# A change to a kernel

A Trainium2 kernel in raw Bass. Each change is traced through the code before it is run; then its result is given, and at the end why.

## The inputs

From the reference program:

~~~python
kernel_name = 'mk_decoder_postln_d1_seqx_r4_87b41d'
~~~

The reference program's inputs, by name, type and shape:

~~~text
x: float32 [32, 128, 256]
ctx_1024: float32 [32, 128, 256]
L0_attn_qkv_weights: float32 [256, 768]
L0_xattn_Wq: float32 [256, 256]
L0_xattn_Wk: float32 [256, 256]
L0_xattn_Wv: float32 [256, 256]
L0_ffn_gate_w: float32 [256, 8]
L0_ffn_gate_b: float32 [8]
L0_ffn_sw1: float32 [1, 256, 512]
L0_ffn_sb1: float32 [1, 512]
L0_ffn_sw2: float32 [1, 256, 256]
L0_ffn_sb2: float32 [1, 256]
L0_ffn_rw1: float32 [8, 256, 512]
L0_ffn_rb1: float32 [8, 512]
L0_ffn_rw2: float32 [8, 256, 256]
L0_ffn_rb2: float32 [8, 256]
~~~

## The kernel

This version passes the check below. Parts that the changes do not touch are left out, as marked.

~~~python
from contextlib import ExitStack
import numpy as np
import concourse.bass as bass
from concourse import mybir
F32 = mybir.dt.float32
BF16 = mybir.dt.bfloat16
U32 = mybir.dt.uint32
I32 = mybir.dt.int32
ALU = mybir.AluOpType
ACT = mybir.ActivationFunctionType
AX_X = mybir.AxisListType.X
P = 128
B, S, D = 32, 128, 256
DC = D // P
H, DH = 16, 16
NU = S // DH
GB = P // DH
NG = B // GB
NE, TOPK, FFN = 8, 2, 256
VW = 32
CG = P // VW
BANK = 512
REGION = B * S + P
TILES = B * S * TOPK // P + NE - 1
IDLE_ROW = NE * REGION
IDLE = TILES - B * S * TOPK // P
XROWS = IDLE_ROW + IDLE * P
PACKET = D + 1
PADDING = B * S * TOPK
QB = 4
# ... lines 31 to 34 left out
assert S == P and GB * DH == P and H * DH == D
def shape_tables():
    i = np.arange(P)
    ident = np.eye(P, dtype=np.float32)
    causal = np.where(i[None, :] <= i[:, None], 0.0, NEG_INF).astype(np.float32)
    diff = (i[None, :] - i[:, None]).astype(np.float64)
    decay = np.where(diff >= 0, GAMMA ** np.maximum(diff, 0), 0.0).astype(np.float32)
    half = D // 2
    pos = i.astype(np.float32)
    scale_vec = (np.arange(0, D, 2, dtype=np.float32) + np.float32(0.4 * D)) / np.float32(1.4 * D)
    scale = scale_vec[:, None] ** (pos / np.float32(SCALE_BASE))[None, :]
    freqs = (1.0 / THETA ** (np.arange(half, dtype=np.float32) / half)).astype(np.float32)
    angle = freqs[:, None] * pos[None, :]
    cos, sin = np.cos(angle), np.sin(angle)
    kc, ks, qc, qs = cos / scale, sin / scale, cos * scale, sin * scale
    rot_cos = np.concatenate([kc, kc, qc, qc], 1)
    rot_sin = np.concatenate([ks, -ks, qs, -qs], 1)
    f32 = np.concatenate([ident, decay, rot_cos, rot_sin,
                          np.tile(np.arange(NE), (P, 1)), np.tile(np.arange(NE) * REGION, (P, 1)),
                          i[:, None], np.tile((np.arange(NE)[None, :] <= np.arange(NE)[:, None]).reshape(-1), (P, 1)),
                          np.tile(np.arange(TILES), (P, 1)), np.tile(np.arange(TILES) * P, (P, 1)),
                          ((np.arange(B)[None, :, None] * S + i[:, None, None]) * TOPK
                           + np.arange(TOPK)[None, None, :]).reshape(P, B * TOPK), PADDING + i[:, None]], 1)
    before = (i[:, None] < i[None, :]).astype(np.float32)
    bf = np.concatenate([ident, causal, before, np.ones((P, P))], 1)
    return np.ascontiguousarray(f32, np.float32), np.ascontiguousarray(bf, np.float32)
def at(k, s, lag):
# ... lines 62 to 75 stand in the diff
        sent = nc.dram_tensor("sent", (XROWS, PACKET), F32).ap()
        back = nc.dram_tensor("back", (PADDING + TILES * P, D), F32).ap()
        ps = ctx.enter_context(nc.psum_tensor("ps", [P, 8, BANK], F32))
        SCORE = [ps[:, 0, :], ps[:, 1, :]]
        PROBT = ps[:, 2, :]
        HEADS = ps[:, 3, :].rearrange("p (h v) -> p h v", v=VW)
        HEADS_T = ps[:, 4, :].rearrange("p (x t) -> p x t", t=P)
        QV = ps[:, 5, :]
        YX = ps[:, 5, 0:D]
        XV = ps[:, 6, 0:D]
        SCX = ps[:, 6, 0:P]
        KQ = ps[:, 6:8, :].rearrange("p b c -> p (b c)")[:, D:3 * D].rearrange("p (r t) -> p r t", t=P)
        TR = ps[:, 7, D:2 * D]
        GATE = ps[:, 7, 0:3 * NE]
        tf = sb("tf", [P, 10 * P + 2 * NE + 1 + NE * NE + 2 * TILES + B * TOPK + 1])
        ident = tf[:, 0:P]
# ... lines 92 to 112 left out
        attn_only = sb("attn_only", [P, BH + BY])
        taken = [0]
        def take(*dims):
            lo, names = taken[0], "abcd"[:len(dims)]
            taken[0] += int(np.prod(dims))
            assert taken[0] <= BH + BY
            return attn_only[:, lo:taken[0]].rearrange(f"p ({' '.join(names)}) -> p {' '.join(names)}",
                                                       **dict(zip(names, dims)))
        wqkv_sb = take(DC, 3 * D)
        xT = take(2, DC, P)
        kp = take(2, 2, 2 * DH, NU)
        qT = take(2, DC, P)
        FREE_EARLY = taken[0] // (2 * FFN)
        xwq_sb = take(DC, D)
        xwk_sb = take(DC, D)
# ... lines 128 to 134 stand in the diff
        gate_b_sb = sb("gate_b_sb", [P, 3 * NE])
        sw1_sb = sb("sw1_sb", [P, DC, 2 * FFN])
        sw2_sb = sb("sw2_sb", [P, FFN // P, D])
        sb1_sb = sb("sb1_sb", [P, 2 * FFN // P])
        sb2_sb = sb("sb2_sb", [P, D])
        first_use = sb("first_use", [P, 6 * GB * D])
        def part(n, *dims):
# ... lines 142 to 148 stand in the diff
        assert RW1 + NE * FFN // P * D <= 6 * GB * D
        va = sb("va", [P, 2, H, VW])
        nmax = sb("nmax", [P, 2, H])
        prob = sb("prob", [P, 2, H, P])
# ... lines 153 to 161 stand in the diff
        mv1 = sb("mv1", [P, 2, 2])
        rstd1 = sb("rstd1", [P, 2, 1])
        x1 = sb("x1", [P, 2, D])
        x1T = sb("x1T", [P, 2, DC, P])
        xv = sb("xv", [P, 2, D])
        products = sb("products", [P, 2, 2, 4, P])
        ra, rb = products[:, 0, :, :, :], products[:, 1, :, :, :]
        rot = sb("rot", [P, 2, 4, P])
        scx = sb("scx", [P, 2, P])
        res2 = sb("res2", [P, 2, D])
        bn2 = sb("bn2", [P, 2, 6])
        mv2 = sb("mv2", [P, 2, 2])
        rstd2 = sb("rstd2", [P, 2, 1])
        x2 = sb("x2", [P, 2, D])
# ... lines 176 to 214 left out
        x2T4 = prob[:, 0, :, :].rearrange("p h t -> p (h t)").rearrange("p (r b c t) -> p r b c t", r=2, b=QB, c=DC)
        x2n = prob[:, 1, :, :].rearrange("p h t -> p (h t)").rearrange("p (r b d) -> p r b d", r=2, b=QB)
        ssil = pT[:, :, :, :].rearrange("p (r f) n t -> p r f (n t)", r=2)
        sgh = products[:, :, :, :, :].rearrange("p r f n t -> p r f (n t)")
        ya = first_use[:, 4096:6144].rearrange("p (r b d) -> p r b d", r=2, b=QB)
        yb = first_use[:, 6144:8192].rearrange("p (r b d) -> p r b d", r=2, b=QB)
        got = first_use[:, 8192:12288].rearrange("p (r b j d) -> p r b j d", r=2, b=QB, j=TOPK)
        yc = sb("yc", [P, 2, QB, D])
        y3 = sb("y3", [P, 2, QB, D])
        cw4 = sb("cw4", [P, 2, QB, TOPK])
        bn3 = sb("bn3", [P, 2, QB, 6])
        mv3 = sb("mv3", [P, 2, QB, 2])
        var3 = sb("var3", [P, 2, QB])
        rstd3 = sb("rstd3", [P, 2, QB])
        shift3 = sb("shift3", [P, 2, QB])
        ident_in = sem("ident_in")
        tables_in = sem("tables_in")
# ... lines 232 to 247 stand in the diff
        kp_in = [sem("kp_in0"), sem("kp_in1")]
        qv_made = sem("qv_made")
        q_set = sem("q_set")
        v_set = sem("v_set")
        scored = sem("scored")
        maxed = sem("maxed")
        expd = sem("expd")
        p_turned = sem("p_turned")
        pT_set = sem("pT_set")
        oT_set = sem("oT_set")
        heads_turned = sem("heads_turned")
        heads_made = sem("heads_made")
        den_set = sem("den_set")
        att_set = sem("att_set")
        res1_set = sem("res1_set")
# ... lines 263 to 267 left out
        xkv_made = sem("xkv_made")
# ... lines 269 to 271 left out
        rot_q = sem("rot_q")
# ... lines 273 to 351 left out
                for k in range(first, end):
                    for s in range(2):
                        step(k, s, lambda lag: 0 <= 2 * k + s - lag < B)
            peeled(-LOAD_AHEAD // 2, FIRST_K)
            with eng.Fori(FIRST_K, END_K) as k:
                for s in range(2):
                    step(k, s, lambda lag: True)
            peeled(END_K, (B + LAST_LAG + 1) // 2)
        def after(eng, what, count):
            if not isinstance(count, int) or count > 0:
                eng.wait_ge(what, count)
        def kk_of(g):
            return first_use[:, g * GB * D:(g + 1) * GB * D]
        def rows_done(count):
# ... lines 366 to 381 stand in the diff
                eng.dma_start(sb1_sb[:, :], sb1[0].rearrange("(c p) -> p c", p=P), allow_slow_non_contiguous=True).then_inc(small_in, 16)
                eng.dma_start(sb2_sb[:, :], sb2.broadcast_to([P, D])).then_inc(small_in, 16)
                eng.dma_start(tf[:, P:], table_f32[:, P:]).then_inc(tables_in, 16)
                eng.dma_start(tb[:, :], table_bf16).then_inc(tables_in, 16)
                for w, src in ((xwq_sb, xwq), (xwk_sb, xwk), (xwv_sb, xwv)):
                    eng.dma_start(w[:, :, :], src.rearrange("(c p) n -> p c n", p=P)).then_inc(xw_in, 16)
            def store_k(g):
# ... lines 389 to 407 stand in the diff
                    eng.dma_start(rb_h[:, e * 2 * FFN:(e + 1) * 2 * FFN], rb1[e:e + 1, :].broadcast_to([P, 2 * FFN])
                                  ).then_inc(rb_in, 16)
            def load_turned(q, r):
                eng.dma_start(x2T4[:, r, :, :, :], x2T_dram[bass.ds(q * QB, QB)].rearrange("b p c t -> p b c t")
                              ).then_inc(x2T4_in[r], 16)
            def load_rows(q, r):
                eng.dma_start(x2n[:, r, :, :], x2_dram[bass.ds(q * QB, QB)].rearrange("b p d -> p b d")
                              ).then_inc(x2n_in[r], 16)
            def step(k, s, live):
                if live(-2):
# ... lines 418 to 424 stand in the diff
                    after(eng, scored, (t - 1) * 4)
                    if isinstance(t, int) and t < 2:
                        eng.wait_ge(consts_set, 2)
                    for j in range(GB):
                        lo = 16 * j
                        eng.dma_start(kp[lo:lo + DH, r, j % 2, :, :].rearrange("p a u -> p (a u)"),
                                      k_dram[t, :, j, :]).then_inc(kp_in[r], 16)
# ... lines 432 to 438 stand in the diff
                        eng.dma_start(sw1_sb[:, :, :], sw1[0].rearrange("(c p) n -> p c n", p=P)).then_inc(ffn_in, 16)
                        eng.dma_start(sw2_sb[:, :, :], sw2[0].rearrange("(c p) n -> p c n", p=P)).then_inc(ffn_in, 16)
                    for e in range(2 * (2 * k + s - 2), 2 * (2 * k + s - 1)):
                        lo = e * DC * 2 * FFN
                        eng.dma_start(rw1_sb[:, lo:lo + DC * 2 * FFN].rearrange("p (c n) -> p c n", c=DC),
                                      rw1[e].rearrange("(c p) n -> p c n", p=P)).then_inc(ffn_in, 16)
                        lo = e * FFN // P * D
                        eng.dma_start(rw2_sb[:, lo:lo + FFN // P * D].rearrange("p (c n) -> p c n", c=FFN // P),
                                      rw2[e].rearrange("(c p) n -> p c n", p=P)).then_inc(ffn_in, 16)
# ... lines 448 to 455 stand in the diff
                    after(eng, res1_set, t - 1)
                    eng.dma_start(xn[:, r, :], x[t]).then_inc(xn_in[r], 16)
                if isinstance(k, int) and 2 * k + s == B:
                    eng.wait_ge(qv_made, B)
                    eng.wait_ge(scored, 4 * B)
                    load_rb_h(0, FREE_EARLY)
                if live(4):
                    kk_, r = at(k, s, 4)
                    t = kk_ * 2 + r
                    eng.wait_ge(x2b_set, t + 1)
                    eng.dma_start(x2_dram[t], x2b[:, r, :]).then_inc(x2_stored[r], 16)
                    eng.wait_ge(x2T_set, t + 1)
                    eng.dma_start(x2T_dram[t], x2T[:, r, :, :]).then_inc(x2T_stored[r], 16)
                if isinstance(k, int) and 2 * k + s == B:
# ... lines 470 to 474 left out
                if isinstance(k, int) and 2 * k + s == B + 1:
# ... lines 476 to 478 left out
                    eng.dma_start(rb_y, rb2.rearrange("(o e) n -> o (e n)", o=1).broadcast_to([P, BY])).then_inc(rb_in, 16)
# ... lines 480 to 544 left out
        def _(eng):
# ... lines 546 to 550 left out
            eng.memset(va[:, :, :, DH:DH + 1], 1.0)
            eng.memset(kp[:, :, :, :, :], 0.0).then_inc(consts_set, 1)
            eng.wait_ge(consts_set, 2)
            def step(k, s, live):
# ... lines 555 to 560 left out
                k2, r2 = at(k, s, 2)
                t2 = k2 * 2 + r2
                if live(2):
                    eng.wait_ge(mv1_set, 2 * t2 + 2)
                    eng.tensor_tensor(rstd1[:, r2, :], mv1[:, r2, 1:2], neg_half[:, 0:1], ALU.pow).then_inc(rstd1_set, 1)
                    turn_into(t2, r2, 0, rot_k)
                if live(4):
                    kk_, r = at(k, s, 4)
# ... lines 569 to 574 left out
                if live(3):
                    kk_, r = at(k, s, 3)
# ... lines 577 to 579 left out
                if live(6):
                    kk_, r = at(k, s, 6)
                    eng.wait_ge(pos_set, kk_ * 2 + r + 1)
                if live(2):
                    turn_into(t2, r2, 2, rot_q)
# ... lines 585 to 588 left out
                if live(6):
                    kk_, r = at(k, s, 6)
# ... lines 591 to 614 left out
                for n in range(4):
                    product(4 * k + n, n % 2)
                    send_back((n - 2) % 4)
            for i in range(TILES // 4 * 4, TILES):
                product(i, i % 2)
                send_back((i - 2) % 4)
            for i in range(TILES - 2, TILES):
                eng.wait_ge(yg_set, i + 1)
                eng.wait_ge(packet_row, i + 1)
                send_back(i % 4)
            def root(q, r):
                eng.wait_ge(mv3_set, (q + 1) * (QB + 1))
                eng.tensor_tensor(rstd3[:, r, :], var3[:, r, :], neg_half[:, :], ALU.pow).then_inc(rstd3_set, 1)
            with eng.Fori(0, NQ // 2) as k:
                for r in range(2):
# ... lines 630 to 665 stand in the diff
            eng.wait_ge(small_in, 64)
            eng.wait_ge(consts_set, 2)
            def project(k, s, lag):
                kk_, r = at(k, s, lag)
                t = kk_ * 2 + r
                eng.wait_ge(xT_in[r], kk_ * 16 + 16)
                after(eng, res2_set, t - 3)
                after(eng, q_set, t)
                after(eng, v_set, t)
                for m in range(DC):
                    for c in range(DC):
                        eng.matmul(QV[:, m * P:(m + 1) * P], wqkv_sb[:, c, m * P:(m + 1) * P], xT[:, r, c, :],
                                   start=(c == 0), stop=(c == DC - 1))
                for c in range(DC):
                    mm = eng.matmul(QV[:, D:2 * D], xT[:, r, c, :], wqkv_sb[:, c, 2 * D:3 * D],
                                    start=(c == 0), stop=(c == DC - 1))
                mm.then_inc(qv_made, 1)
            def scores(k, s, u):
                kk_, r = at(k, s, 0)
# ... lines 685 to 693 left out
                for c in range(2):
                    for e in range(2):
                        n = 2 * c + e
                        mm = eng.matmul(bank[:, n * P:(n + 1) * P].rearrange("p (d u) -> p d u", u=NU),
                                        qT[32 * u:32 * u + 32, r, c, :],
                                        kp[32 * u:32 * u + 32, r, e, c * DH:(c + 1) * DH, :],
                                        start=False, stop=(n == 3), skip_group_check=True)
                mm.then_inc(scored, 1)
            def turn_probs(k, s, u):
                kk_, r = at(k, s, 1)
# ... lines 704 to 706 left out
                for n in range(4):
                    mm = eng.transpose(PROBT[:, n * P:(n + 1) * P], prob[:, r, 4 * u + n, :], ident)
                mm.then_inc(p_turned, 1)
            def weigh(k, s, u0):
                kk_, r = at(k, s, 1)
# ... lines 712 to 716 left out
                for c in range(2):
                    for u in (u0, u0 + 1):
                        for e in range(2):
                            h = 8 * c + 2 * u + e
                            lo = h % CG * VW
                            mm = eng.matmul(HEADS_T[lo:lo + VW, h // CG, :], va[:, r, h, :], pT[:, u, 2 * c + e, :],
                                            start=True, stop=True)
                mm.then_inc(heads_made, 1)
            def shared_half(r, f, half, bank0=0):
                cols = half * FFN + f * P
                for c in range(DC):
                    mm = eng.matmul(ps[:, bank0 + 2 * f + half, :].rearrange("p (b t) -> p b t", b=QB),
                                    sw1_sb[:, c, cols:cols + P], x2T4[:, r, :, c, :],
                                    start=(c == 0), stop=(c == DC - 1))
                if half == 1:
                    mm.then_inc(shid_made, 1)
            def shared(q, k, r, bank0=0):
                eng.wait_ge(x2T4_in[r], k * 16 + 16)
                for f in range(FFN // P):
                    after(eng, sgh_set, (q - 1) * 2 + f + 1 if not isinstance(q, int) or q >= 2 else 0)
                    for half in range(2):
                        shared_half(r, f, half, bank0)
# ... lines 739 to 752 left out
            def step(k, s, live):
                n = 2 * k + s
                k2, r2 = at(k, s, 2)
                t2 = k2 * 2 + r2
                k3, r3 = at(k, s, 3)
                t3 = k3 * 2 + r3
                k4, r4 = at(k, s, 4)
                t4 = k4 * 2 + r4
                if isinstance(k, int) and n == 0:
                    eng.wait_ge(kk_set, 4 * NG)
                if live(0):
                    scores(k, s, 0)
                if live(1):
                    turn_probs(k, s, 0)
                if live(2):
                    eng.wait_ge(oT_set, t2 + 1)
                    after(eng, att_set, t2)
# ... lines 770 to 784 stand in the diff
                    for c in range(DC):
                        mm = eng.transpose(TR[:, c * P:(c + 1) * P], x2[:, r4, c * P:(c + 1) * P], ident)
                    mm.then_inc(x2_turned, 1)
                if live(3):
                    eng.wait_ge(rot_set, 4 * t3 + 4)
                    eng.wait_ge(xv_set, t3 + 1)
                    for m in range(2):
                        mm = eng.matmul(SCX, rot[:, r3, m, :], rot[:, r3, 2 + m, :], start=(m == 0), stop=(m == 1))
                    mm.then_inc(scx_made, 1)
                if live(0):
                    scores(k, s, 1)
# ... lines 796 to 802 stand in the diff
                            eng.matmul(KQ[:, m, :], xwk_sb[:, c, m:D:2], cT[:, r2, c, :],
                                       start=(c == 0), stop=(c == DC - 1))
                    for c in range(DC):
                        mm = eng.matmul(XV, cT[:, r2, c, :], xwv_sb[:, c, :], start=(c == 0), stop=(c == DC - 1))
                    mm.then_inc(xkv_made, 1)
                if live(1):
                    weigh(k, s, 0)
                if live(0):
                    scores(k, s, 2)
                if live(1):
                    turn_probs(k, s, 2)
                if live(3):
                    eng.wait_ge(scx_set, t3 + 1)
                    eng.wait_ge(q_set, rows_done(t3 + 4))
                    eng.wait_ge(v_set, rows_done(t3 + 4))
                    eng.matmul(YX, scx[:, r3, :], xv[:, r3, :], start=True, stop=True).then_inc(yx_made, 1)
# ... lines 819 to 826 stand in the diff
                        k5, r5 = at(k, s, 5)
                        eng.wait_ge(picks_set, k5 * 2 + r5 + 1)
                        after(eng, gc_set, n - 4)
                    if live(2):
                        for c in range(DC):
                            mm = eng.transpose(TR[:, c * P:(c + 1) * P], x1[:, r2, c * P:(c + 1) * P], ident)
                    if live(4):
                        for c in range(DC):
                            mm = eng.matmul(GATE[:, 0:NE], x2T[:, r4, c, :], gate_w_sb[:, c, :], start=(c == 0), stop=(c == DC - 1))
                    if live(5):
                        eng.matmul(GATE[:, NE:2 * NE], before_bf, picks[:, r5, :], start=True, stop=True)
                        mm = eng.matmul(GATE[:, 2 * NE:3 * NE], ones_bf, picks[:, r5, :], start=True, stop=True)
                    mm.then_inc(mid_made, 1)
                if isinstance(k, int):
# ... lines 841 to 849 left out
                if live(2):
                    eng.wait_ge(x1T_set, t2 + 1)
                    after(eng, gc_set, n - 3)
                    for m in range(2):
                        for c in range(DC):
                            mm = eng.matmul(KQ[:, 2 + m, :], xwq_sb[:, c, m:D:2], x1T[:, r2, c, :],
                                            start=(c == 0), stop=(c == DC - 1))
                    mm.then_inc(xq_made, 1)
# ... lines 858 to 862 left out
            XGT = ps[:, 2, 0:D]
            GHT = ps[:, 3, 0:FFN]
            def turn_x(i, slot, loads):
                eng.wait_ge(xg_in[slot], loads * 16)
                after(eng, xgT_set, i)
                for c in range(DC):
                    mm = eng.transpose(XGT[:, c * P:(c + 1) * P], xg[:, slot, c * P:(c + 1) * P], ident)
                mm.then_inc(xg_turned, 1)
            def turn_h(i, r):
                eng.wait_ge(gh_set, i + 1)
                after(eng, ghT_set, i)
                for c in range(FFN // P):
                    mm = eng.transpose(GHT[:, c * P:(c + 1) * P], gate_h[:, r, c * P:(c + 1) * P], ident)
                mm.then_inc(gh_turned, 1)
            def hidden(i, r, e):
                eng.wait_ge(xgT_set, i + 1)
                after(eng, hid_set, i - 1)
                for c in range(DC):
                    mm = eng.matmul(ps[:, r, :], xgT[:, r, c, :],
                                    rw1_sb[:, bass.ds(e * (DC * 2 * FFN) + c * 2 * FFN, 2 * FFN)],
                                    start=(c == 0), stop=(c == DC - 1))
                mm.then_inc(hid_made, 1)
            def result(i, r, e):
# ... lines 886 to 889 left out
                for c in range(FFN // P):
                    mm = eng.matmul(ps[:, 4 + r, 0:D], ghT[:, r, c, :],
                                    rw2_sb[:, bass.ds(e * (FFN // P * D) + c * D, D)],
                                    start=(c == 0), stop=(c == FFN // P - 1))
                mm.then_inc(yg_made, 1)
# ... lines 895 to 920 left out
            def output(q, r, b):
                for c in range(FFN // P):
                    mm = eng.matmul(ps[:, 4 + b, 0:D], sgh[:, r, c, b * P:(b + 1) * P], sw2_sb[:, c, :],
                                    start=(c == 0), stop=(c == FFN // P - 1))
                mm.then_inc(sy_made, 1)
# ... lines 926 to 935 left out
            turn_h(TILES - 1, (TILES - 1) % 2)
            output(0, 0, 3)
            result(TILES - 1, (TILES - 1) % 2, before)
            eng.wait_ge(yg_set, TILES - 1)
            output(0, 0, 1)
            eng.wait_ge(yg_set, TILES)
            output(0, 0, 0)
            for r in range(2):
                shared(2 + r, 1, r)
                outputs(1 + r, 1 - r)
            with eng.Fori(2, NQ // 2) as k:
                for r in range(2):
                    shared(2 * k + r, k, r)
                    outputs(2 * k + r - 1, 1 - r)
# ... lines 950 to 961 stand in the diff
                eng.wait_ge(maxed, t * 4 + u + 1)
                after(eng, p_turned, (t - 2) * 4 + u + 1)
                for n in range(4):
                    ins = eng.activation(prob[:, r, 4 * u + n, :], SCORE[u % 2][:, n * P:(n + 1) * P], ACT.Exp,
                                         bias=nmax[:, r, 4 * u + n:4 * u + n + 1])
                ins.then_inc(expd, 1)
            def out_probs(k, s, u):
                kk_, r = at(k, s, 1)
                t = kk_ * 2 + r
                eng.wait_ge(p_turned, t * 4 + u + 1)
                after(eng, heads_made, 2 * t - 1 + u // 2)
                eng.copy(pT[:, u, :, :].rearrange("p n t -> p (n t)"), PROBT).then_inc(pT_set, 1)
            def step(k, s, live):
                n = 2 * k + s
                kp_, rp = at(k, s, -1)
                tp = kp_ * 2 + rp
                k1, r1 = at(k, s, 1)
                t1 = k1 * 2 + r1
                k2, r2 = at(k, s, 2)
                t2 = k2 * 2 + r2
                k4, r4 = at(k, s, 4)
                t4 = k4 * 2 + r4
                if live(1):
                    out_probs(k, s, 0)
                if live(0):
                    exps(k, s, 0)
                if live(4):
                    eng.wait_ge(x2_turned, t4 + 1)
# ... lines 990 to 999 stand in the diff
                    exps(k, s, 1)
                if live(2):
                    eng.wait_ge(xkv_made, t2 + 1)
                    after(eng, yx_made, t2 - 1)
                    eng.copy(xv[:, r2, :], XV).then_inc(xv_set, 1)
                if live(1):
                    out_probs(k, s, 2)
                if live(0):
                    exps(k, s, 2)
                if live(2):
                    eng.wait_ge(mid_made, t2 + 1)
                    after(eng, xq_made, t2 - 1)
                    eng.copy(x1T[:, r2, :, :].rearrange("p c t -> p (c t)"), TR).then_inc(x1T_set, 1)
                if live(1):
# ... lines 1014 to 1020 left out
                if live(-1):
                    eng.wait_ge(qv_made, tp + 1)
                    after(eng, scored, (tp - 1) * 4)
                    eng.mul(qT[:, rp, :, :].rearrange("p c t -> p (c t)"), QV[:, 0:D], 1.0 / np.sqrt(DH)).then_inc(q_set, 1)
# ... lines 1025 to 1027 left out
                    eng.copy(va[:, rp, :, 0:DH], QV[:, D:2 * D].rearrange("p (h d) -> p h d", d=DH)).then_inc(v_set, 1)
                if live(1):
                    eng.wait_ge(heads_made, 2 * t1 + 2)
                    after(eng, heads_turned, t1)
                    eng.copy(oT[:, :, :].rearrange("p x t -> p (x t)"), ps[:, 4, :]).then_inc(oT_set, 1)
            phases(eng, step)
            def shared(q, r, bank0=0, chunks=range(FFN // P)):
                for f in chunks:
                    eng.wait_ge(shid_made, 2 * q + f + 1)
                    after(eng, sgh_set, (q - 2) * 2 + f + 1)
                    eng.activation(ssil[:, r, f, :], ps[:, bank0 + 2 * f, :], ACT.Silu, bias=sb1_sb[:, f:f + 1]).then_inc(ssil_set, 1)
# ... lines 1039 to 1054 left out
            def out_x(i, r):
                eng.wait_ge(xg_turned, i + 1)
                after(eng, hid_made, i - 1)
                eng.copy(xgT[:, r, :, :].rearrange("p c t -> p (c t)"), ps[:, 2, 0:D]).then_inc(xgT_set, 1)
            def out_h(i, r):
                eng.wait_ge(gh_turned, i + 1)
                after(eng, yg_made, i - 1)
                eng.copy(ghT[:, r, :, :].rearrange("p c t -> p (c t)"), ps[:, 3, 0:FFN]).then_inc(ghT_set, 1)
# ... lines 1063 to 1083 left out
                after(eng, out_stored[r], k * 16)
                for b in range(QB):
                    eng.activation(y3[:, r, b, :], yc[:, r, b, :], ACT.Identity, bias=shift3[:, r, b:b + 1],
                                   scale=rstd3[:, r, b:b + 1]).then_inc(y3_set, 1)
            def gate_and_finish(q, k, r):
                shared(q + 2, r, chunks=[0])
                finish(q, k, r)
                shared(q + 2, r, chunks=[1])
            for r in range(2):
                shared(2 + r, r)
                finish(r, 0, r)
            with eng.Fori(1, NQ // 2 - 1) as k:
                for r in range(2):
                    gate_and_finish(2 * k + r, k, r)
            for r in range(2):
# ... lines 1099 to 1117 stand in the diff
                                    ps[:, 4 + j, :].rearrange("p (u a) -> p u a", u=2)).then_inc(kk_set, 1)
            eng.wait_ge(tables_in, 32)
            eng.wait_ge(consts_set, 2)
            eng.tensor_copy(base[:, :], region_rows).then_inc(base_set, 1)
            eng.tensor_scalar(zeros[:, D:PACKET], padding_row, 0.0, None, ALU.add).then_inc(zeros_set, 1)
            def maxes(k, s, u):
                kk_, r = at(k, s, 0)
                t = kk_ * 2 + r
                eng.wait_ge(scored, t * 4 + u + 1)
                after(eng, expd, (t - 2) * 4 + u + 1)
                eng.tensor_reduce(nmax[:, r, 4 * u:4 * u + 4], SCORE[u % 2].rearrange("p (h j) -> p h j", j=P),
                                  AX_X, ALU.max, negate=True).then_inc(maxed, 1)
            def stats(t, r, res, bn, res_set, bn_set):
                eng.wait_ge(res_set, t + 1)
                eng.bn_stats(bn[:, r, :], res[:, r, :]).then_inc(bn_set, 1)
# ... lines 1133 to 1136 left out
            def step(k, s, live):
                n = 2 * k + s
                k2, r2 = at(k, s, 2)
                t2 = k2 * 2 + r2
                k3, r3 = at(k, s, 3)
                t3 = k3 * 2 + r3
                k5, r5 = at(k, s, 5)
                t5 = k5 * 2 + r5
                k6, r6 = at(k, s, 6)
# ... lines 1146 to 1176 left out
                if live(2):
                    eng.wait_ge(heads_turned, t2 + 1)
                    eng.reciprocal(rden[:, r2, :], HEADS[:, :, DH]).then_inc(den_set, 1)
                    eng.wait_ge(den_set, t2 + 1)
                    eng.tensor_tensor(att[:, r2, :].rearrange("p (h d) -> p h d", d=DH), HEADS[:, :, 0:DH],
                                      rden[:, r2, :].unsqueeze(2).broadcast_to([P, H, DH]), ALU.mult).then_inc(att_set, 1)
                    eng.wait_ge(att_set, t2 + 1)
                    eng.wait_ge(xn_in[r2], k2 * 16 + 16)
                    after(eng, x1_set, t2 - 1)
                    eng.tensor_tensor(res1[:, r2, :], att[:, r2, :], xn[:, r2, :], ALU.add).then_inc(res1_set, 1)
                    stats(t2, r2, res1, bn1, res1_set, bn1_set)
                    eng.wait_ge(bn1_set, t2 + 1)
                if live(0):
                    maxes(k, s, 1)
                if live(2):
                    moments(t2, r2, bn1, mv1, mv1_set)
# ... lines 1193 to 1199 left out
                if live(2):
                    eng.wait_ge(rstd1_set, t2 + 1)
                    after(eng, mid_made, t2 - 1)
                    after(eng, res2_set, t2 - 1)
                    eng.tensor_scalar(x1[:, r2, :], res1[:, r2, :], mv1[:, r2, 0:1], rstd1[:, r2, :],
# ... lines 1205 to 1209 left out
                if live(2):
                    eng.wait_ge(xv_set, t2 + 1)
                    after(eng, rot_set, 4 * (t2 - 1))
                    for into, table in ((ra, rot_cos), (rb, rot_sin)):
                        eng.tensor_tensor(into[:, r2, 0:2, :], KQ[:, 0:2, :], table[:, 0:2, :], ALU.mult).then_inc(rot_k, 1)
# ... lines 1215 to 1227 left out
                if live(4) or live(5):
                    eng.wait_ge(mid_made, n - 1)
                    if live(2):
                        eng.wait_ge(x1T_set, t2 + 1)
# ... lines 1232 to 1235 left out
                if live(4):
                    k4, r4 = at(k, s, 4)
# ... lines 1238 to 1246 left out
                if live(2):
                    eng.wait_ge(xq_made, t2 + 1)
                    for into, table in ((ra, rot_cos), (rb, rot_sin)):
                        eng.tensor_tensor(into[:, r2, 2:4, :], KQ[:, 2:4, :], table[:, 2:4, :], ALU.mult).then_inc(rot_q, 1)
# ... lines 1251 to 1275 left out
            def shared(q, r, bank0=0, chunks=range(FFN // P)):
                for f in chunks:
                    eng.wait_ge(ssil_set, 2 * q + f + 1)
                    after(eng, sy_made, (q - 1) * QB)
                    eng.scalar_tensor_tensor(out=sgh[:, r, f, :], in0=ps[:, bank0 + 2 * f + 1, :],
# ... lines 1281 to 1285 left out
            def biased(i, r, e):
                eng.wait_ge(hid_made, i + 1)
                after(eng, gh_set, i - 1)
                eng.tensor_tensor(hid[:, r, :], ps[:, r, :], rb_h[:, bass.ds(e * (2 * FFN), 2 * FFN)], ALU.add).then_inc(hid_set, 1)
# ... lines 1290 to 1297 left out
            def out_y(i, r, sent_before, e):
                eng.wait_ge(yg_made, i + 1)
                after(eng, yg_out[r], sent_before * 16)
                eng.tensor_tensor(yg[:, r, :], ps[:, 4 + r, 0:D], rb_y[:, bass.ds(e * D, D)], ALU.add).then_inc(yg_set, 1)
# ... lines 1302 to 1342 left out
            def add_shared(q, r, more, done):
                source, target = more
                for b in range(QB):
# ... lines 1346 to 1348 left out
                    eng.tensor_tensor(target[:, r, b, :], ps[:, 4 + b, 0:D], source[:, r, b, :], ALU.add).then_inc(done, 1)
# ... lines 1350 to 1393 left out
                for r in range(2):
                    close(2 * k + r, k, r)
            for r in range(2):
                close(NQ - 2 + r, NQ // 2 - 1, r, hidden=False)
            shifts_of(NQ - 1, 1)
_INS = ['x', 'ctx_1024', 'L0_attn_qkv_weights', 'L0_xattn_Wq', 'L0_xattn_Wk', 'L0_xattn_Wv', 'L0_ffn_gate_w',
        'L0_ffn_gate_b', 'L0_ffn_sw1', 'L0_ffn_sb1', 'L0_ffn_sw2', 'L0_ffn_sb2', 'L0_ffn_rw1', 'L0_ffn_rb1',
        'L0_ffn_rw2', 'L0_ffn_rb2']
def kernel(**inputs):
    import concourse.bacc as _bacc
    from concourse.bass_utils import run_bass_kernel_spmd as _run
    import ml_dtypes
    nc = _bacc.Bacc("TRN2", target_bir_lowering=False, num_devices=1)
    arrays = {name: np.ascontiguousarray(inputs[name]) for name in _INS}
# ... lines 1408 to 1413 stand in the diff
    decoder_kernel(nc, *args, out)
    r = _run(nc, [{f"in_{name}": a for name, a in arrays.items()}], core_ids=[0])
    return r.results[0]["out_0"]
~~~

## The check

Each version is built for the chip and then run in the instruction-level simulator with its race detector on. The run must end, and the outputs must be finite and agree with the reference within bounds. A version can fail by a data race, a semaphore race, a deadlock, NaN or inf, wrong values, a read of memory that it has not written, or a refusal by the build. The simulator fills memory that was never written with NaN and refuses most reads of bytes that still belong to an earlier tile.

## Change 1, to the kernel above

~~~diff
--- before.py
+++ after.py
@@ -62,14 +62,13 @@
     off = s - lag
     return k + off // 2, off % 2
 def decoder_kernel(nc, x, ctx_1024, wqkv, xwq, xwk, xwv, gate_w, gate_b, sw1, sb1, sw2, sb2,
-                   rw1, rb1, rw2, rb2, table_f32, table_bf16, out):
+                   rw1, rb1, rw2, rb2, table_f32, table_bf16, x_turned, x_blocks, ctx_turned, out):
     ctx = ExitStack()
     with ctx:
         def sb(name, shape, dt=F32):
             return ctx.enter_context(nc.sbuf_tensor(name, shape, dt))
         def sem(name):
             return ctx.enter_context(nc.semaphore(name))
-        xT_dram = nc.dram_tensor("xT_dram", (B, P, DC, P), F32).ap()
         k_dram = nc.dram_tensor("k_dram", (B, DH, GB, 2 * DH * NU), F32).ap()
         x2_dram = nc.dram_tensor("x2_dram", (B, P, D), F32).ap()
         x2T_dram = nc.dram_tensor("x2T_dram", (B, P, DC, P), F32).ap()
@@ -128,7 +127,6 @@
         xwv_sb = take(DC, D)
         cT = take(2, DC, P)
         xn = take(2, D)
-        cn = sb("cn", [P, 2, D])
         rb_h = attn_only[:, 0:BH]
         rb_y = attn_only[:, BH:BH + BY]
         gate_w_sb = sb("gate_w_sb", [P, DC, NE])
@@ -142,7 +140,6 @@
             names = "abcd"[:len(dims)]
             return first_use[:, n * GB * D:(n + 1) * GB * D].rearrange(
                 f"p ({' '.join(names)}) -> p {' '.join(names)}", **dict(zip(names, dims)))
-        xin = [part(NG + r, GB, D) for r in range(2)]
         RW1 = NE * DC * 2 * FFN
         rw1_sb = first_use[:, 0:RW1]
         rw2_sb = first_use[:, RW1:RW1 + NE * FFN // P * D]
@@ -153,9 +150,9 @@
         pT = sb("pT", [P, 4, 4, P])
         oT = sb("oT", [P, H // CG, P])
         rden = sb("rden", [P, 2, H])
-        xTn = pT[:, :, :, :].rearrange("p u n t -> p (u n t)").rearrange("p (b c t) -> p b c t", b=GB, c=DC)
-        xTu = [prob[:, r, :, :].rearrange("p h t -> p (h t)").rearrange("p (c u b i) -> p c u b i", c=DC, u=NU, b=GB)
-               for r in range(2)]
+        xTu = ([prob[:, r, :, :].rearrange("p h t -> p (h t)").rearrange("p (u c b i) -> p u c b i", c=DC, u=NU, b=GB)
+                for r in range(2)]
+               + [part(NG + r, NU, DC, GB * DH).rearrange("p u c (b i) -> p u c b i", b=GB) for r in range(2)])
         att = sb("att", [P, 2, D])
         res1 = sb("res1", [P, 2, D])
         bn1 = sb("bn1", [P, 2, 6])
@@ -232,16 +229,12 @@
         w_in = sem("w_in")
         xw_in = sem("xw_in")
         consts_set = sem("consts_set")
-        xin_in = [[sem(f"xin_in{r}{half}") for half in range(2)] for r in range(2)]
-        cn_in = [sem("cn_in0"), sem("cn_in1")]
-        x_turned = sem("x_turned")
-        c_turned = sem("c_turned")
+        first_in = [sem(f"first_in{j}") for j in range(4)]
+        xTu_in = [sem(f"xTu_in{g}") for g in range(NG)]
+        wk_in = sem("wk_in")
+        cT_in = [sem("cT_in0"), sem("cT_in1")]
         k_made = sem("k_made")
-        xTn_set = sem("xTn_set")
-        cT_set = sem("cT_set")
-        xTu_set = sem("xTu_set")
         kk_set = sem("kk_set")
-        xT_stored = sem("xT_stored")
         k_stored = sem("k_stored")
         xT_in = [sem("xT_in0"), sem("xT_in1")]
         xn_in = [sem("xn_in0"), sem("xn_in1")]
@@ -366,16 +359,17 @@
             return min(count, B) if isinstance(count, int) else count
         @block.sync
         def _(eng):
-            def load_x(g):
-                for half in range(2):
-                    rows = GB // 2
-                    eng.dma_start(xin[g % 2][:, half * rows:(half + 1) * rows, :],
-                                  x[g * GB + half * rows:g * GB + (half + 1) * rows].rearrange("b p d -> p b d")
-                                  ).then_inc(xin_in[g % 2][half], 16)
+            wqkv_rows = wqkv.rearrange("(c p) n -> p c n", p=P)
+            eng.dma_start(wqkv_sb[:, :, D:2 * D], wqkv_rows[:, :, D:2 * D]).then_inc(wk_in, 16)
+            for j in range(4):
+                eng.dma_start(xTu[0][:, 2 * j:2 * j + 2, :, :, :].rearrange("p u c b i -> p (u c b i)"),
+                              x_blocks[0, :, 2 * j:2 * j + 2].rearrange("p u n -> p (u n)")).then_inc(first_in[j], 16)
+            for g in range(1, NG):
+                eng.dma_start(xTu[g][:, :, :, :, :].rearrange("p u c b i -> p (u c b i)"),
+                              x_blocks[g].rearrange("p u n -> p (u n)")).then_inc(xTu_in[g], 16)
             eng.dma_start(ident, table_f32[:, 0:P]).then_inc(ident_in, 16)
-            load_x(0)
-            eng.dma_start(wqkv_sb[:, :, :], wqkv.rearrange("(c p) n -> p c n", p=P)).then_inc(w_in, 16)
-            load_x(1)
+            for n in (0, 2):
+                eng.dma_start(wqkv_sb[:, :, n * D:(n + 1) * D], wqkv_rows[:, :, n * D:(n + 1) * D]).then_inc(w_in, 16)
             def load_small():
                 eng.dma_start(gate_w_sb[:, :, :], gate_w.rearrange("(c p) n -> p c n", p=P)).then_inc(small_in, 16)
                 eng.dma_start(gate_b_sb[:, 0:NE], gate_b.rearrange("(o n) -> o n", o=1).broadcast_to([P, NE])).then_inc(small_in, 16)
@@ -389,19 +383,9 @@
                 eng.wait_ge(kk_set, g * 4 + 4)
                 eng.dma_start(k_dram[g * GB:(g + 1) * GB].rearrange("b i g f -> (b i) (g f)"),
                               kk_of(g)).then_inc(k_stored, 16)
-            def store_x(g):
-                eng.wait_ge(xTn_set, g * 4 + 4)
-                eng.dma_start(xT_dram[g * GB:(g + 1) * GB].rearrange("b p c t -> p b c t"), xTn[:, :, :, :]).then_inc(xT_stored, 16)
-            for g in range(NG):
-                store_x(g)
-                if g + 2 < NG:
-                    eng.wait_ge(x_turned, g * 4 + 4)
-                    load_x(g + 2)
-                if g == 0:
-                    load_small()
-                else:
-                    store_k(g - 1)
-            eng.wait_ge(xT_stored, 16)
+            load_small()
+            for g in range(NG - 1):
+                store_k(g)
             eng.wait_ge(k_stored, 16)
             def load_rb_h(first, end):
                 for e in range(first, end):
@@ -418,7 +402,7 @@
                     kk_, r = at(k, s, -2)
                     t = kk_ * 2 + r
                     after(eng, qv_made, t - 1)
-                    eng.dma_start(xT[:, r, :, :], xT_dram[t]).then_inc(xT_in[r], 16)
+                    eng.dma_start(xT[:, r, :, :], x_turned[t]).then_inc(xT_in[r], 16)
                 if live(-1):
                     kk_, r = at(k, s, -1)
                     t = kk_ * 2 + r
@@ -432,7 +416,6 @@
                 if isinstance(k, int) and 2 * k + s == -1:
                     store_k(NG - 1)
                 if isinstance(k, int) and 2 * k + s == 1:
-                    eng.wait_ge(xT_stored, 16 * NG)
                     eng.wait_ge(k_stored, 16 * NG)
                 if isinstance(k, int) and 1 < 2 * k + s <= 1 + NE // 2:
                     if 2 * k + s == 2:
@@ -448,8 +431,8 @@
                 if live(0):
                     kk_, r = at(k, s, 0)
                     t = kk_ * 2 + r
-                    after(eng, c_turned, t - 1)
-                    eng.dma_start(cn[:, r, :], ctx_1024[t]).then_inc(cn_in[r], 16)
+                    after(eng, xkv_made, t - 1)
+                    eng.dma_start(cT[:, r, :, :], ctx_turned[t]).then_inc(cT_in[r], 16)
                 if live(1):
                     kk_, r = at(k, s, 1)
                     t = kk_ * 2 + r
@@ -630,36 +613,27 @@
                     root(2 * k + r, r)
         @block.tensor
         def _(eng):
-            eng.wait_ge(ident_in, 16)
-            def turn_group(g):
-                for j in range(4):
-                    if j % 2 == 0:
-                        eng.wait_ge(xin_in[g % 2][j // 2], g // 2 * 16 + 16)
-                    if g > 0:
-                        eng.wait_ge(xTu_set, (g - 1) * 8 + 2 * j + 2)
-                    for i in range(4):
-                        mm = eng.transpose(ps[:, j, i * P:(i + 1) * P],
-                                           xin[g % 2][:, 2 * j + i // 2, (i % 2) * P:(i % 2 + 1) * P], ident)
-                    mm.then_inc(x_turned, 1)
             def project_k(g):
                 if g == 0:
-                    eng.wait_ge(w_in, 16)
-                eng.wait_ge(xTu_set, g * 8 + 8)
+                    eng.wait_ge(wk_in, 16)
+                else:
+                    eng.wait_ge(xTu_in[g], 16)
                 for j in range(4):
+                    if g == 0:
+                        eng.wait_ge(first_in[j], 16)
                     if g > 0:
                         eng.wait_ge(kk_set, (g - 1) * 4 + j + 1)
                     for i in range(2):
                         for c in range(DC):
                             mm = eng.matmul(ps[:, 4 + j, i * D:(i + 1) * D].rearrange("p (g c d) -> p g c d", c=2, d=DH),
-                                            xTu[g % 2][:, c, 2 * j + i, :, :].rearrange("p b i -> p (b i)"),
+                                            xTu[g][:, 2 * j + i, c, :, :].rearrange("p b i -> p (b i)"),
                                             wqkv_sb[:, c, D:2 * D].rearrange("p (c g d) -> p g c d", c=2, d=DH),
                                             start=(c == 0), stop=(c == DC - 1))
                     mm.then_inc(k_made, 1)
-            turn_group(0)
             for g in range(NG):
-                if g + 1 < NG:
-                    turn_group(g + 1)
                 project_k(g)
+            eng.wait_ge(ident_in, 16)
+            eng.wait_ge(w_in, 32)
             eng.wait_ge(kk_set, 4 * NG - 2)
             eng.wait_ge(tables_in, 32)
             eng.wait_ge(xw_in, 48)
@@ -770,15 +744,6 @@
                     for b in range(H // CG):
                         mm = eng.transpose(ps[:, 3, b * P:(b + 1) * P], oT[:, b, :], ident)
                     mm.then_inc(heads_turned, 1)
-                if live(1):
-                    k1, r1 = at(k, s, 1)
-                    t1 = k1 * 2 + r1
-                    eng.wait_ge(cn_in[r1], k1 * 16 + 16)
-                    after(eng, rot_q, 2 * (t1 - 1))
-                    after(eng, cT_set, t1)
-                    for c in range(DC):
-                        mm = eng.transpose(ps[:, 7, c * P:(c + 1) * P], cn[:, r1, c * P:(c + 1) * P], ident)
-                    mm.then_inc(c_turned, 1)
                 if live(4):
                     eng.wait_ge(x2_set, t4 + 1)
                     eng.wait_ge(rot_q, 2 * rows_done(t4 + 2))
@@ -796,7 +761,7 @@
                 if live(1):
                     turn_probs(k, s, 1)
                 if live(2):
-                    eng.wait_ge(cT_set, t2 + 1)
+                    eng.wait_ge(cT_in[r2], k2 * 16 + 16)
                     after(eng, scx_set, t2)
                     for m in range(2):
                         for c in range(DC):
@@ -819,8 +784,6 @@
                 if live(2) or live(3) or live(4) or live(5):
                     if live(2):
                         eng.wait_ge(x1_set, t2 + 1)
-                    if live(1):
-                        eng.wait_ge(cT_set, t1 + 1)
                     if live(4):
                         eng.wait_ge(x2T_set, t4 + 1)
                     if live(5):
@@ -950,12 +913,6 @@
             outputs(NQ - 1, 1)
         @block.scalar
         def _(eng):
-            for g in range(NG):
-                if g > 0:
-                    eng.wait_ge(xT_stored, g * 16)
-                for j in range(4):
-                    eng.wait_ge(x_turned, g * 4 + j + 1)
-                    eng.copy(xTn[:, 2 * j:2 * j + 2, :, :].rearrange("p b c t -> p (b c t)"), ps[:, j, :]).then_inc(xTn_set, 1)
             def exps(k, s, u):
                 kk_, r = at(k, s, 0)
                 t = kk_ * 2 + r
@@ -990,10 +947,6 @@
                     after(eng, x2T_stored[r4], k4 * 16)
                     after(eng, mid_made, n - 3)
                     eng.copy(x2T[:, r4, :, :].rearrange("p c t -> p (c t)"), TR).then_inc(x2T_set, 1)
-                if live(1):
-                    eng.wait_ge(c_turned, t1 + 1)
-                    after(eng, xkv_made, t1 - 1)
-                    eng.copy(cT[:, r1, :, :].rearrange("p c t -> p (c t)"), ps[:, 7, 0:D]).then_inc(cT_set, 1)
                 if live(1):
                     out_probs(k, s, 1)
                 if live(0):
@@ -1099,19 +1052,7 @@
                 finish(NQ - 2 + r, NQ // 2 - 1, r)
         @block.vector
         def _(eng):
-            def out_turned(g):
-                if g >= 2:
-                    eng.wait_ge(k_made, (g - 1) * 4)
-                for j in range(4):
-                    eng.wait_ge(xTn_set, g * 4 + j + 1)
-                    for i in range(2):
-                        eng.tensor_copy(xTu[g % 2][:, :, :, 2 * j + i, :],
-                                        ps[:, j, i * D:(i + 1) * D].rearrange("p (c u i) -> p c u i", c=DC, i=DH)
-                                        ).then_inc(xTu_set, 1)
-            out_turned(0)
             for g in range(NG):
-                if g + 1 < NG:
-                    out_turned(g + 1)
                 for j in range(4):
                     eng.wait_ge(k_made, g * 4 + j + 1)
                     eng.tensor_copy(kk_of(g).rearrange("p (a u) -> p u a", u=NU)[:, 2 * j:2 * j + 2, :],
@@ -1408,6 +1349,11 @@
     table_f32, table_bf16 = shape_tables()
     arrays["table_f32"] = table_f32
     arrays["table_bf16"] = table_bf16.astype(ml_dtypes.bfloat16)
+    rows = arrays["x"]
+    arrays["x_turned"] = np.ascontiguousarray(rows.reshape(B, S, DC, P).transpose(0, 3, 2, 1))
+    arrays["x_blocks"] = np.ascontiguousarray(rows.reshape(NG, GB, NU, DH, DC, P).transpose(0, 5, 2, 4, 1, 3)
+                                              ).reshape(NG, P, NU, DC * GB * DH)
+    arrays["ctx_turned"] = np.ascontiguousarray(arrays["ctx_1024"].reshape(B, S, DC, P).transpose(0, 3, 2, 1))
     args = [nc.dram_tensor(f"in_{name}", a.shape, mybir.dt.from_np(a.dtype), kind="ExternalInput").ap()
             for name, a in arrays.items()]
     out = nc.dram_tensor("out_0", (B, S, D), F32, kind="ExternalOutput").ap()
~~~

### Trace

1. Hunks in order.
 - Signature: adds `x_turned, x_blocks, ctx_turned`; the body drops the DRAM tensor `xT_dram`.
 - SBUF: `cn` and the two `xin` parts go. `xTn` goes. `xTu` becomes four tiles in (u c b i) order, two on `prob` and two on `first_use` parts 4 and 5.
 - Semaphores: `xin_in`, `cn_in`, `x_turned`, `c_turned`, `xTn_set`, `cT_set`, `xTu_set`, `xT_stored` go. `first_in[4]`, `xTu_in[4]`, `wk_in`, `cT_in[2]` come.
 - Sync: loads the K columns, x blocks, ident, then the Q and V columns. `store_x` goes. `xT` and `cT` are loaded from the turned inputs.
 - Tensor: `turn_group` and the context transposes into bank 7 go, with their waits.
 - Scalar: the `xTn` and `cT` copies go.
 - Vector: `out_turned` goes.
 - Host: three arrays are added.

2. Names and argument order. `arrays` holds 16 inputs, `table_f32`, `table_bf16`, `x_turned`, `x_blocks`, `ctx_turned`, and `out` comes last. The signature has the same order. The semaphore named `x_turned` is gone, so the parameter is not shadowed. The tensor `step` loses its definition of `k1, r1, t1`. The printed use, `cT_set, t1 + 1`, is removed as well, while `weigh` and `turn_probs` compute their own. Some lines of that step are left out, and no use can be read there.

3. Layout of `x_blocks`. `reshape(NG, GB, NU, DH, DC, P)` splits b = 8g + b', s = 16u + i, d = 128c + p. `transpose(0, 5, 2, 4, 1, 3)` gives (g, p, u, c, b, i), and each u then holds 2·8·16 = 256 values. The tile is "p (u c b i)" with 8·256 = 2048 columns, the size of `prob[:, r]` and of one part (GB·D = 2048). The old `xTu` took "p (c u i)" from a transposed row, so s = 16u + i as well. `xTu[g][:, 2 * j + i, c, :, :]` selects the same u and c and gives 128 stationary columns ordered (b i), as before. Values agree.

4. Layout of the other two. `reshape(B, S, DC, P).transpose(0, 3, 2, 1)` gives [b, p, c, t], which matches `xT[:, r, :, :]` and `cT[:, r, :, :]` of [P, DC, P]. The old transposes put cn[t, cP+p] at column cP+t. Same values.

5. Do the first matmuls read landed data? Group 0 waits `wk_in` 16, and j waits `first_in[j]` 16. That DMA fills u = 2j and 2j+1, exactly what i = 0, 1 read. Groups 1 to 3 wait `xTu_in[g]` 16. Each semaphore carries one DMA, so the full 16 means landed. The Q and V columns share `w_in`, but the wait is for 32, the total of both, before any `project`. `ident_in` is waited before any transpose.

6. Are the `xTu` tiles overwritten too early? Tiles 0 and 1 lie in `prob`. The first `exps` waits `maxed`, which follows `scored`, issued by the tensor engine after all of `project_k`; the skill page on TensorE says matmuls start and complete in program order. Tiles 2 and 3 lie in parts 4 and 5, columns 8192 to 12287. `kk_of(g)` writes only parts 0 to 3. Expert weights arrive from n = 2, after `k_stored` 64 at n = 1. The last store waited `kk_set` 16, which follows `k_made` 16. Closed.

7. K projection banks. PSUM bank 4+j is rewritten for g only after `kk_set` (g-1)·4+j+1; for g = 3, j = 3 that is 12. `kk_set` 14 precedes the first `project` into bank 5; count 14 includes j = 1 of the last group, which reads bank 5. `kk_set` 16 is waited at n = 0, before banks 6 and 7 are used.

8. K stores. The loop issues `store_k(0..2)`, then `wait_ge(k_stored, 16)`. Can increments of several stores mix to reach 16 before store 0 has landed? The old loop also issued stores 0, 1 and 2 with only `kk_set` waits and then waited 16, so the order of increments and waits on this semaphore is unaltered, though the gap between stores is shorter. In the new code stores 1 and 2 are issued only after `kk_set` 8 and 12, each 16 fp32 matmuls of 256 columns later. On hardware mixing stays conceivable, since the Trainium skill (DMA: Bandwidth & Descriptors) says DMAs in flight on one semaphore may fill the count together. The change creates no new pair of increments and wait here, so a small doubt remains. Reads of group 1 and up begin at t = 8, well after the 64 wait at n = 1.

9. `cT` slots. Row t is loaded after `xkv_made` ≥ t-1, meaning row t-2, same slot, has been consumed. For t = 0 and 1 there is no wait and nothing occupied the slot; for t = 2 the count is 1; for t = 31 it is 30. The consumer waits `cT_in[r2]` at k2·16+16: rows 0 and 1 at 16, row 30 at 256. No later DMA on that slot can be in flight then. `xkv_made` comes after both the KQ and XV matmuls that read `cT`.

10. Deadlock from the later wait? At step n the sync engine now waits for `xkv_made` n-1, which tensor step n produces. That needs `kp` of row n (sync step n-1), `xn` of row n-3 and `cT` of row n-2 (sync step n-2), and the x2 stores of row n-7 for the slot of row n-5 (sync step n-3). `kp` of row n+1 is issued before the wait in sync step n. Nothing behind the wait is needed by tensor step n up to `xkv_made`. At n = 33 `live(0)` is false and no wait occurs. Closed.

11. Bank 7 after the removed `rot_q` wait. Readers are vector on `KQ[:, 2:4]` and `GATE`, and scalar on `TR`. The first tensor write of step n ≥ 4 is the x2 transpose, which still waits `rot_q` 2·rows_done(t4+2), i.e. 2(n-2), the same count the removed block used. At n = 3 that block is dead, and the first write is the x1 transpose into `TR`. It waits `x1_set` 2, incremented by vector in its step 3, behind its step-2 `rot_q` reads on a strict FIFO queue. At n = 2 no reader exists. Scalar's x2T copy is closed by `x2T_set` t4+1 before the mid matmuls, and its x1T copy by `x1T_set` before the xq matmuls.

12. Bank 6 after the removed `cT_set` wait. Writing `KQ[:, 0:2]` for row t2 must follow vector's `rot_k` read and scalar's XV copy of row t2-1. At n = 3 the preceding `live(3)` block waits `rot_set` 4 and `xv_set` 1 for row 0; a middle n does the same with t3 = t2-1. SCX of the previous row is closed by `scx_set` t2. Ordered.

13. Tail and legality. The bias loads over `attn_only` cover `cT` together with `xwk_sb` and `xwv_sb`, which the same matmuls read last. Their waits are partly left out, but the `cT` reader is unchanged. The new DMAs run HBM to SBUF in fp32 from the sync queue with contiguous last dimensions. SBUF shrinks by `cn`, and the semaphore count falls from 12 removed to 11 added. Scalar loses its early waits, yet its first work waits `qv_made`, issued after tensor waited `small_in` and `consts_set`.

14. No certain fault was found. The riskiest new access is the x1 transpose into bank 7 at n = 3, closed by `x1_set` behind the FIFO vector reads; next is the `cT` reload, closed by `after(eng, xkv_made, t - 1)`. The remaining doubt is the shared `k_stored` count and the lines left out. The forecast is a pass.

Verdict before the run: it passes the check (chance of passing: 88 in 100).

### Result

The version failed with a semaphore race.

~~~text
SemaphoreRace: SP (I-79) waits for semaphore $118 k_stored >= 16, which can be met by SP (I-73) (incremented it to 16) and also by SP (I-77) (incremented it to 48): on hardware the wait may pass after either.
~~~

## Trying a fix

The sync queue's `k_stored >= 16` wait follows `store_k(0)`, `store_k(1)` and `store_k(2)`, whose increments total 16, 32 and 48. The message pairs 16 with I-73 and 48 with I-77: stores 0 and 2. `kk_set` 12 proves only that the third block was computed, not that store 0 landed. Step 8 raised this mixing but missed the deleted ordering: `store_x(2)` followed store 0, and scalar's `xT_stored` 48 wait led through `xTn_set` 16 to `store_x(3)`, then store 2. The wait must count every store already issued: 16 * (NG - 1) = 48. This also covers store 1. `store_k(NG - 1)` follows the wait, and the later wait for 64 counts all four. The other new load semaphores carry one DMA, are waited at their total, or are guarded between reuses.

~~~diff
--- before.py
+++ after.py
@@ -387,5 +387,5 @@
             for g in range(NG - 1):
                 store_k(g)
-            eng.wait_ge(k_stored, 16)
+            eng.wait_ge(k_stored, 16 * (NG - 1))
             def load_rb_h(first, end):
                 for e in range(first, end):
~~~

Only all three issued stores can make 48, and the fourth is issued after the wait, so no uncounted increment can satisfy it. The stores need only `kk_set` 12, which the sync queue already awaited, so no cycle of waits arises. No space or semaphore is added. The remaining risk is a second fault hidden by the first, in the removed bank 7 waits or in left-out lines; the printed waits appear to order those accesses. Chance of passing: 87 in 100.

The patched version passed the check.

The run confirms that a count of 48 closes the message, and no second fault showed; the patched version was not run on a chip. The patch cures the fault. It gives up an overlap: the first steps' loads now also wait for stores 1 and 2, although the first `kp` loads read only store 0's rows. Counting every store already issued is not the only cure: a wait for 16 right after `store_k(0)`, before `store_k(1)` is issued, would also prove that store 0 landed. The forecast leaves the left-out lines open.

## Why change 1 failed

The Trainium skill's DMA page decides: DMAs in flight on one semaphore can fill its count together. Before the change, sync had waited for proof of store 0's landing before it reached its own wait, so mixed increments did no harm there. A chip could be harmed: early engines of stores 1 and 2 can complete the 16 while part of store 0 is missing, and the `kp` load then reads stale `k_dram` (not run).

The trace in hindsight. Step 8 reached the right wait, asked the right question and answered it wrongly. It said "The old loop also issued stores 0, 1 and 2 with only `kk_set` waits" and "The change creates no new pair of increments and wait here". The old loop called `store_x(g)` before each `store_k(g - 1)`, with `eng.wait_ge(xTn_set, g * 4 + 4)`, and scalar's copies stood behind `eng.wait_ge(xT_stored, g * 16)`.

What step 8 needed was to follow the removed wait for g = 3 back to a completed DMA issued after `store_k(0)`. Both transfers have 128 as their slowest dimension, so both use all 16 engines, and the skill's DMA page says a strongly ordered increment lands after every earlier write of its engine. Step 8 cited that page's warning on shared semaphores, then left the matter as a small doubt although no line ordered the three stores' completions. Step 14 carried that doubt into a forecast of a pass. The recounts in steps 7 and 13 (`kk_set` 14, twelve semaphores out and eleven in) hold.

To carry over. When a change deletes or moves a wait or a DMA, on any engine, that helped to order DMAs sharing a semaphore, check each wait below the issued total again, and trace what the deleted waits proved about the earlier DMAs. Where the wait counts DMAs, an increment that it does not count must be ordered after the wait or after the increments that it counts, unless it is already proved to the waiting engine that the counted DMAs landed.
